# Start of the superstep window and the transpose times in the static schedule of the fused lookup, projection and MLP kernel

A Trainium2 kernel in raw Bass, reviewed for correctness before it was run.

## The reference

~~~python
import numpy as np
import jax
import jax.numpy as jnp
def _softmax(x, axis=-1):
    return jax.nn.softmax(x, axis=axis)
def _gelu(x):
    return jax.nn.gelu(x, approximate=True)
def _silu(x):
    return jax.nn.silu(x)
def _sigmoid(x):
    return jax.nn.sigmoid(x)
def _layernorm(x, axis=-1, eps=1e-05):
    m = jnp.mean(x, axis=axis, keepdims=True)
    v = jnp.var(x, axis=axis, keepdims=True)
    return (x - m) / jnp.sqrt(v + eps)
def _scatter_add(tgt, idx, src, axis=0):
    return tgt.at[idx].add(src)
def _segment_sum(src, seg, n):
    return jax.ops.segment_sum(src, seg, n)
kernel_name = 'mk_dlrm_tower_d1_rec_r8_107fd1'
def setup_inputs(seed: int=0):
    np.random.seed(seed)
    _w = jnp.asarray
    def _rec_inputs():
        import jax
        import jax.numpy as jnp
        _tk = jax.random.key(seed)
        dense_ctx = jax.random.normal(jax.random.fold_in(_tk, 190), (2048, 16), jnp.float32)
        ids = jnp.stack([jax.random.randint(jax.random.fold_in(_tk, 200 + f), (2048,), 0, v, jnp.int32) for f, v in enumerate([125000, 1250, 1000, 1000, 1000, 1000, 1250, 1250, 1250, 1000, 1000, 1250, 1000, 125000, 12500, 1250, 1250, 12500, 125000, 1000, 1250, 1000, 12500, 12500, 1250, 1250, 1000, 1250, 1250, 1250, 1250, 1250, 12500, 1250, 1000, 1250, 1000, 12500, 12500])], axis=1)
        tbl_0 = 0.05 * jax.random.normal(jax.random.fold_in(_tk, 500 + 0), (125000, 64), jnp.float32)
        tbl_1 = 0.05 * jax.random.normal(jax.random.fold_in(_tk, 500 + 1), (1250, 64), jnp.float32)
        tbl_2 = 0.05 * jax.random.normal(jax.random.fold_in(_tk, 500 + 2), (1000, 64), jnp.float32)
        tbl_3 = 0.05 * jax.random.normal(jax.random.fold_in(_tk, 500 + 3), (1000, 64), jnp.float32)
        tbl_4 = 0.05 * jax.random.normal(jax.random.fold_in(_tk, 500 + 4), (1000, 64), jnp.float32)
        tbl_5 = 0.05 * jax.random.normal(jax.random.fold_in(_tk, 500 + 5), (1000, 64), jnp.float32)
        tbl_6 = 0.05 * jax.random.normal(jax.random.fold_in(_tk, 500 + 6), (1250, 64), jnp.float32)
        tbl_7 = 0.05 * jax.random.normal(jax.random.fold_in(_tk, 500 + 7), (1250, 64), jnp.float32)
        tbl_8 = 0.05 * jax.random.normal(jax.random.fold_in(_tk, 500 + 8), (1250, 64), jnp.float32)
        tbl_9 = 0.05 * jax.random.normal(jax.random.fold_in(_tk, 500 + 9), (1000, 64), jnp.float32)
        tbl_10 = 0.05 * jax.random.normal(jax.random.fold_in(_tk, 500 + 10), (1000, 64), jnp.float32)
        tbl_11 = 0.05 * jax.random.normal(jax.random.fold_in(_tk, 500 + 11), (1250, 64), jnp.float32)
        tbl_12 = 0.05 * jax.random.normal(jax.random.fold_in(_tk, 500 + 12), (1000, 64), jnp.float32)
        tbl_13 = 0.05 * jax.random.normal(jax.random.fold_in(_tk, 500 + 13), (125000, 64), jnp.float32)
        tbl_14 = 0.05 * jax.random.normal(jax.random.fold_in(_tk, 500 + 14), (12500, 64), jnp.float32)
        tbl_15 = 0.05 * jax.random.normal(jax.random.fold_in(_tk, 500 + 15), (1250, 64), jnp.float32)
        tbl_16 = 0.05 * jax.random.normal(jax.random.fold_in(_tk, 500 + 16), (1250, 64), jnp.float32)
        tbl_17 = 0.05 * jax.random.normal(jax.random.fold_in(_tk, 500 + 17), (12500, 64), jnp.float32)
        tbl_18 = 0.05 * jax.random.normal(jax.random.fold_in(_tk, 500 + 18), (125000, 64), jnp.float32)
        tbl_19 = 0.05 * jax.random.normal(jax.random.fold_in(_tk, 500 + 19), (1000, 64), jnp.float32)
        tbl_20 = 0.05 * jax.random.normal(jax.random.fold_in(_tk, 500 + 20), (1250, 64), jnp.float32)
        tbl_21 = 0.05 * jax.random.normal(jax.random.fold_in(_tk, 500 + 21), (1000, 64), jnp.float32)
        tbl_22 = 0.05 * jax.random.normal(jax.random.fold_in(_tk, 500 + 22), (12500, 64), jnp.float32)
        tbl_23 = 0.05 * jax.random.normal(jax.random.fold_in(_tk, 500 + 23), (12500, 64), jnp.float32)
        tbl_24 = 0.05 * jax.random.normal(jax.random.fold_in(_tk, 500 + 24), (1250, 64), jnp.float32)
        tbl_25 = 0.05 * jax.random.normal(jax.random.fold_in(_tk, 500 + 25), (1250, 64), jnp.float32)
        tbl_26 = 0.05 * jax.random.normal(jax.random.fold_in(_tk, 500 + 26), (1000, 64), jnp.float32)
        tbl_27 = 0.05 * jax.random.normal(jax.random.fold_in(_tk, 500 + 27), (1250, 64), jnp.float32)
        tbl_28 = 0.05 * jax.random.normal(jax.random.fold_in(_tk, 500 + 28), (1250, 64), jnp.float32)
        tbl_29 = 0.05 * jax.random.normal(jax.random.fold_in(_tk, 500 + 29), (1250, 64), jnp.float32)
        tbl_30 = 0.05 * jax.random.normal(jax.random.fold_in(_tk, 500 + 30), (1250, 64), jnp.float32)
        tbl_31 = 0.05 * jax.random.normal(jax.random.fold_in(_tk, 500 + 31), (1250, 64), jnp.float32)
        tbl_32 = 0.05 * jax.random.normal(jax.random.fold_in(_tk, 500 + 32), (12500, 64), jnp.float32)
        tbl_33 = 0.05 * jax.random.normal(jax.random.fold_in(_tk, 500 + 33), (1250, 64), jnp.float32)
        tbl_34 = 0.05 * jax.random.normal(jax.random.fold_in(_tk, 500 + 34), (1000, 64), jnp.float32)
        tbl_35 = 0.05 * jax.random.normal(jax.random.fold_in(_tk, 500 + 35), (1250, 64), jnp.float32)
        tbl_36 = 0.05 * jax.random.normal(jax.random.fold_in(_tk, 500 + 36), (1000, 64), jnp.float32)
        tbl_37 = 0.05 * jax.random.normal(jax.random.fold_in(_tk, 500 + 37), (12500, 64), jnp.float32)
        tbl_38 = 0.05 * jax.random.normal(jax.random.fold_in(_tk, 500 + 38), (12500, 64), jnp.float32)
        _rk = jax.random.fold_in(_tk, 7)
        W_top1 = 0.0833333 * jax.random.normal(jax.random.fold_in(_tk, 801), (144, 512), jnp.float32)
        W_top2 = 0.0441942 * jax.random.normal(jax.random.fold_in(_tk, 802), (512, 256), jnp.float32)
        W_top3 = 0.0625 * jax.random.normal(jax.random.fold_in(_tk, 803), (256, 1), jnp.float32)
        b_top1 = jnp.zeros((512,), jnp.float32)
        b_top2 = jnp.zeros((256,), jnp.float32)
        return (dense_ctx, ids, tbl_0, tbl_1, tbl_2, tbl_3, tbl_4, tbl_5, tbl_6, tbl_7, tbl_8, tbl_9, tbl_10, tbl_11, tbl_12, tbl_13, tbl_14, tbl_15, tbl_16, tbl_17, tbl_18, tbl_19, tbl_20, tbl_21, tbl_22, tbl_23, tbl_24, tbl_25, tbl_26, tbl_27, tbl_28, tbl_29, tbl_30, tbl_31, tbl_32, tbl_33, tbl_34, tbl_35, tbl_36, tbl_37, tbl_38, W_top1, b_top1, W_top2, b_top2, W_top3)
    dense_ctx, ids, tbl_0, tbl_1, tbl_2, tbl_3, tbl_4, tbl_5, tbl_6, tbl_7, tbl_8, tbl_9, tbl_10, tbl_11, tbl_12, tbl_13, tbl_14, tbl_15, tbl_16, tbl_17, tbl_18, tbl_19, tbl_20, tbl_21, tbl_22, tbl_23, tbl_24, tbl_25, tbl_26, tbl_27, tbl_28, tbl_29, tbl_30, tbl_31, tbl_32, tbl_33, tbl_34, tbl_35, tbl_36, tbl_37, tbl_38, W_top1, b_top1, W_top2, b_top2, W_top3 = _rec_inputs()
    def _L0_rec_setup():
        import jax, jax.numpy as jnp
        import numpy as np
        B, F, E, UNITS = (1024, 39, 64, 128)
        key = jax.random.key(seed)
        k1, k2 = jax.random.split(key)
        embeds = jax.random.normal(k1, (B, F, E), dtype=jnp.float32)
        inner_w = jax.random.normal(k2, (UNITS, F), dtype=jnp.float32) * (2.0 / (UNITS + F)) ** 0.5
        return {'embeds': embeds, 'inner_w': inner_w}
    _L0_rec_all = _L0_rec_setup()
    _L0_rec_in = {k: v for k, v in _L0_rec_all.items() if k in ('inner_w',)}
    del _L0_rec_all
    return {'dense_ctx': dense_ctx, 'ids': ids, 'tbl_0': tbl_0, 'tbl_1': tbl_1, 'tbl_2': tbl_2, 'tbl_3': tbl_3, 'tbl_4': tbl_4, 'tbl_5': tbl_5, 'tbl_6': tbl_6, 'tbl_7': tbl_7, 'tbl_8': tbl_8, 'tbl_9': tbl_9, 'tbl_10': tbl_10, 'tbl_11': tbl_11, 'tbl_12': tbl_12, 'tbl_13': tbl_13, 'tbl_14': tbl_14, 'tbl_15': tbl_15, 'tbl_16': tbl_16, 'tbl_17': tbl_17, 'tbl_18': tbl_18, 'tbl_19': tbl_19, 'tbl_20': tbl_20, 'tbl_21': tbl_21, 'tbl_22': tbl_22, 'tbl_23': tbl_23, 'tbl_24': tbl_24, 'tbl_25': tbl_25, 'tbl_26': tbl_26, 'tbl_27': tbl_27, 'tbl_28': tbl_28, 'tbl_29': tbl_29, 'tbl_30': tbl_30, 'tbl_31': tbl_31, 'tbl_32': tbl_32, 'tbl_33': tbl_33, 'tbl_34': tbl_34, 'tbl_35': tbl_35, 'tbl_36': tbl_36, 'tbl_37': tbl_37, 'tbl_38': tbl_38, 'W_top1': W_top1, 'b_top1': b_top1, 'W_top2': W_top2, 'b_top2': b_top2, 'W_top3': W_top3, 'L0_rec_inner_w': _L0_rec_in['inner_w']}
def reference(dense_ctx, ids, tbl_0, tbl_1, tbl_2, tbl_3, tbl_4, tbl_5, tbl_6, tbl_7, tbl_8, tbl_9, tbl_10, tbl_11, tbl_12, tbl_13, tbl_14, tbl_15, tbl_16, tbl_17, tbl_18, tbl_19, tbl_20, tbl_21, tbl_22, tbl_23, tbl_24, tbl_25, tbl_26, tbl_27, tbl_28, tbl_29, tbl_30, tbl_31, tbl_32, tbl_33, tbl_34, tbl_35, tbl_36, tbl_37, tbl_38, W_top1, b_top1, W_top2, b_top2, W_top3, L0_rec_inner_w):
    import jax
    import jax.numpy as jnp
    def _L0_rec_ref(embeds, inner_w):
        import jax, jax.numpy as jnp
        import numpy as np
        B, F, E, UNITS = (1024, 39, 64, 128)
        delta = jnp.einsum('uf,bfe->bue', inner_w, embeds)
        lp = jnp.sum(delta * delta, axis=-1)
        return lp
    e = jnp.stack([tbl_0[ids[:, 0]], tbl_1[ids[:, 1]], tbl_2[ids[:, 2]], tbl_3[ids[:, 3]], tbl_4[ids[:, 4]], tbl_5[ids[:, 5]], tbl_6[ids[:, 6]], tbl_7[ids[:, 7]], tbl_8[ids[:, 8]], tbl_9[ids[:, 9]], tbl_10[ids[:, 10]], tbl_11[ids[:, 11]], tbl_12[ids[:, 12]], tbl_13[ids[:, 13]], tbl_14[ids[:, 14]], tbl_15[ids[:, 15]], tbl_16[ids[:, 16]], tbl_17[ids[:, 17]], tbl_18[ids[:, 18]], tbl_19[ids[:, 19]], tbl_20[ids[:, 20]], tbl_21[ids[:, 21]], tbl_22[ids[:, 22]], tbl_23[ids[:, 23]], tbl_24[ids[:, 24]], tbl_25[ids[:, 25]], tbl_26[ids[:, 26]], tbl_27[ids[:, 27]], tbl_28[ids[:, 28]], tbl_29[ids[:, 29]], tbl_30[ids[:, 30]], tbl_31[ids[:, 31]], tbl_32[ids[:, 32]], tbl_33[ids[:, 33]], tbl_34[ids[:, 34]], tbl_35[ids[:, 35]], tbl_36[ids[:, 36]], tbl_37[ids[:, 37]], tbl_38[ids[:, 38]]], axis=1)
    z = _L0_rec_ref(e, L0_rec_inner_w)
    z = z.reshape(z.shape[0], -1)
    h = jnp.concatenate([z, dense_ctx], axis=1)
    h = jnp.maximum(h @ W_top1 + b_top1, 0.0)
    h = jnp.maximum(h @ W_top2 + b_top2, 0.0)
    y = h @ W_top3
    return y
_drawn_inputs = setup_inputs
def setup_inputs(seed=0):
    import zlib
    import numpy as np
    out = dict(_drawn_inputs(seed))
    spreads = {'b_top1': (0.0, 0.344), 'b_top2': (0.0, 0.1)}
    factors = {'tbl_0': 7.667,
     'tbl_1': 6.316,
     'tbl_2': 7.191,
     'tbl_3': 8.0,
     'tbl_4': 6.245,
     'tbl_5': 7.473,
     'tbl_6': 6.799,
     'tbl_7': 6.71,
     'tbl_8': 6.822,
     'tbl_9': 7.213,
     'tbl_10': 6.627,
     'tbl_11': 7.554,
     'tbl_12': 7.503,
     'tbl_13': 8.0,
     'tbl_14': 7.05,
     'tbl_15': 6.046,
     'tbl_16': 6.225,
     'tbl_17': 7.23,
     'tbl_18': 6.545,
     'tbl_19': 8.0,
     'tbl_20': 6.564,
     'tbl_21': 7.459,
     'tbl_22': 6.405,
     'tbl_23': 6.855,
     'tbl_24': 6.506,
     'tbl_25': 7.432,
     'tbl_26': 6.481,
     'tbl_27': 5.987,
     'tbl_28': 7.94,
     'tbl_29': 6.66,
     'tbl_30': 8.0,
     'tbl_31': 6.829,
     'tbl_32': 7.129,
     'tbl_33': 6.942,
     'tbl_34': 6.631,
     'tbl_35': 7.569,
     'tbl_36': 6.833,
     'tbl_37': 7.87,
     'tbl_38': 7.973}
    for name, (base, spread) in spreads.items():
        noise = np.random.default_rng([zlib.crc32(name.encode()), seed]).standard_normal(out[name].shape)
        drawn = base * np.exp(spread * noise) if base else spread * noise
        out[name] = jnp.asarray(drawn.astype(out[name].dtype))
    for name, factor in factors.items():
        out[name] = (out[name] * factor).astype(out[name].dtype)
    return out
~~~

## The kernel before

This version deadlocked:

~~~text
DeadlockException: Deadlock detected!
simulate(): machine quiescent with 6 timeline(s) still parked — deadlock:
  core 0 I-225: parked on SemWait { wait: SyncWait { sync_type: semaphore, id: 146, ant_name: Some("projected"), wait_mode: sem_ge_imm, wait_value: Some(15), wait_reg: None }, receive_overhead_ns: 0 }
  core 0 I-4838: parked on SemWait { wait: SyncWait { sync_type: semaphore, id: 136, ant_name: Some("xh_ready"), wait_mode: sem_ge_reg, wait_value: None, wait_reg: Some("DVE_tmp_4835") }, receive_overhead_ns: 7 }
  core 0 I-4840: parked on DeviceAcquire { device: Engine { engine: DVE, component: WAIT_STAGE }, role: OTHER, parts: DeviceParts { mask: 65535, mode: 0 } }
  core 0 I-5521: parked on SemWait { wait: SyncWait { sync_type: semaphore, id: 135, ant_name: Some("turned_up"), wait_mode: sem_ge_reg, wait_value: None, wait_reg: Some("Pool_tmp_1668") }, receive_overhead_ns: 8 }
  core 0 I-5525: parked on SemWait { wait: SyncWait { sync_type: semaphore, id: 134, ant_name: Some("filled"), wait_mode: sem_ge_reg, wait_value: None, wait_reg: Some("PE_tmp_2456") }, receive_overhead_ns: 12 }
  core 0 I-5551: parked on SemWait { wait: SyncWait { sync_type: semaphore, id: 135, ant_name: Some("turned_up"), wait_mode: sem_ge_reg, wait_value: None, wait_reg: Some("Activation_tmp_3904") }, receive_overhead_ns: 4 }
  Core 0: PE waits for DVE, DVE waits for ACT, ACT waits for PE.
  The program has branches, so an instruction said to be still to come may never run.
[cut]
~~~

~~~python
from contextlib import ExitStack
import concourse.bass as bass
import numpy as np
from concourse import mybir
F32 = mybir.dt.float32
BF16 = mybir.dt.bfloat16
F16 = mybir.dt.float16
F32R = mybir.dt.float32r
I32 = mybir.dt.int32
ALU = mybir.AluOpType
ACT = mybir.ActivationFunctionType
AX = mybir.AxisListType
P = 128
B, F, E, U = 2048, 39, 64, 128
D, H1, H2 = 16, 512, 256
TB = 128
NB = 2 * TB
STEPS = B // NB
KP = 125
PAIR_CH = [8] * 6 + [10]
PAIRS = len(PAIR_CH)
N_ONEHOT = 2 * PAIRS
MAX_CH = max(PAIR_CH)
PARTS = 3
J = 3
EG = 22
PITCH = J * EG
KT = J * F
UNITS = EG // 2
ORDER = [(u, j) for u in range(UNITS) for j in range(J) if 2 * u + 1 + EG * j < E]
QUADS = len(ORDER) // 2
FIRST_OF_UNIT = [min(n for n, o in enumerate(ORDER) if o[0] == u) for u in range(UNITS)] + [E // 2]
XR = 4
XS = 3
MOVES = 3 * J
SQ = 2
OHR = 2
STAGES = 4
HALVES = (slice(0, 4), slice(4, N_ONEHOT))
JOBS = [
    ("look", (0, 0), -0.9), ("look", (0, 1), -0.8), ("mlp", 0, 3), ("look", (1, 0), 3.5),
    ("look", (1, 1), 4.5), ("mlp", 1, 6.5), ("look", (2, 0), 7), ("look", (2, 1), 7),
    ("mlp", 2, 9.5), ("look", (3, 0), 10), ("look", (3, 1), 10.5), ("mlp", 3, 11.5),
    ("look", (4, 0), 12), ("look", (4, 1), 12.5), ("look", (5, 0), 13.5), ("look", (5, 1), 13.5),
    ("look", (6, 0), 15.5), ("look", (6, 1), 17),
]
assert len(JOBS) % 2 == 0
LEAD = 5.2
START = -6
TURN_AT = [2 * u - LEAD for u in range(UNITS)]
TURN_LAG = 0.2
HIGH_LAG = -0.1
LOW_LAG = 0.5
PAIR_AT = [2 * u + 0.6 * j for u, j in ORDER]
QUAD_AT = [PAIR_AT[2 * q + 1] + 0.6 for q in range(QUADS)]
SQUARE_LAG = 0.1
ADD_LAG = 0.6
JOB_LAG = 0.4
FILL_LAG = 0.6
READ_LAG = -0.2
HOT_LEAD = 2.7
HOT_AT = [at - HOT_LEAD for kind, what, at in JOBS if kind == "look" and what[1] == 0]
CAST_AT = max(HOT_AT) + 1
def mlp_jobs(s):
    for n, (kind, part, at) in enumerate(JOBS):
        if kind == "mlp":
            yield n, max(at, EG - 0.6) if part >= 2 and isinstance(s, int) and s == STEPS - 1 else at
def last_in_ring(n, ring, slot):
    return max(m for m in range(n) if m % ring == slot)
def timetable(rows, s):
    steps = [(at + k * EG, k, name, n) for k in (-1, 0, 1) for at, name, n in rows(s + k)
             if START <= at + k * EG < START + EG]
    return [step[1:] for step in sorted(steps, key=lambda step: step[0])]
LOOKS = 2 * PAIRS
MLP_READS = [2, 4, 6, 7]
MLPS = MLP_READS[-1]
def build(nc, tables, ids, ids_by_field, dense_t, w_t, w1, b1, w2, b2, w3, out):
    with ExitStack() as ctx:
        def sb(name, shape, dt):
            return ctx.enter_context(nc.sbuf_tensor(name, shape, dt))
        def pb(name, shape, dt):
            return ctx.enter_context(nc.psum_tensor(name, shape, dt))
        def sem(name):
            return ctx.enter_context(nc.semaphore(name))
        x_all = sb("x_all", [P, 4, F * PITCH], F32)
        x = [x_all[:, k, :] for k in range(4)]
        x_slots = [t.rearrange("p (f c) -> p f c", c=PITCH) for t in x]
        stage = [x_all[0:KP, 2:4, :].rearrange("p k c -> p (k c)")[:, k * 2 * MAX_CH * E:][:, 0:2 * ch * E]
                 .rearrange("p (q c e) -> p q c e", q=2, c=ch)
                 for k, ch in [(n % STAGES, ch) for n, ch in enumerate(PAIR_CH)]]
        idx = [sb(f"idx{k}", [P, F], I32) for k in range(4)]
        idb = sb("idb", [KP, N_ONEHOT, NB], I32)
        idh = sb("idh", [KP, N_ONEHOT, NB], F16)
        onehot = [sb(f"onehot{k}", [KP, MAX_CH, 2, NB], BF16) for k in range(OHR)]
        table = [sb(f"table{k}", [KP, 2, ch, PARTS, E], BF16) for k, ch in enumerate(PAIR_CH)]
        row_no = {ch: sb(f"row_no{ch}", [KP, ch], F32) for ch in sorted(set(PAIR_CH))}
        xh = sb("xh", [KT, XR, 2, NB], F32R)
        xl = sb("xl", [KT, XR, 2, NB], F32R)
        xs = [sb(f"xs{k}", [3 * F, J, 2, NB], F32R) for k in range(XS)]
        w3t = sb("w3t", [3 * F, U], F32)
        wh3 = sb("wh3", [3 * F, U], F32R)
        ws = sb("ws", [3 * F, U], F32R)
        ident = sb("ident", [P, P], F32)
        ones = sb("ones", [P, P], F32)
        sq = [sb(f"sq{k}", [P, 4 * NB], F32) for k in range(SQ)]
        acc_all = sb("acc_all", [P, 2, 4 * NB], F32)
        acc = [acc_all[:, k, :] for k in range(2)]
        z = [sb(f"z{k}", [P, NB], F32) for k in range(2)]
        dense = sb("dense", [P, B], F32R)
        dense_f = acc_all[0:D, :, :].rearrange("p k c -> p (k c)")
        y = [sb(f"y{k}", [1, NB], F32) for k in range(2)]
        w1z = sb("w1z", [P, H1], F32)
        w1d = sb("w1d", [P, H1], F32R)
        w2s = sb("w2s", [P, H1 // P, H2], F32)
        w3s = sb("w3s", [P, H2 // P], F32)
        b1s = sb("b1s", [P, H1 // P], F32)
        b2s = sb("b2s", [P, H2 // P], F32)
        h1 = sb("h1", [P, H1 // P, NB], F32)
        w1d_f = h1[0:D, 0:2, :].rearrange("p k c -> p (k c)")
        h2 = sb("h2", [P, H2 // P, NB], F32)
        delta = [pb(f"delta{k}", [P, 4 * NB], F32) for k in range(2)]
        turned = [pb(f"turned{k}", [P, 2, 2, TB], F32) for k in range(2)]
        side = [pb(f"side{k}", [P, 512], F32) for k in range(2)]
        idx_in = [sem(f"idx_in{k}") for k in range(4)]
        gathered = [sem(f"gathered{k}") for k in range(4)]
        idb_in = [sem(f"idb_in{half}") for half in range(2)]
        tables_in = [sem(f"tables_in{k}") for k in range(PAIRS)]
        wj_in = sem("wj_in")
        mlp_in = sem("mlp_in")
        rest_in = sem("rest_in")
        stored = [sem(f"stored{k}") for k in range(2)]
        pads_zero = sem("pads_zero")
        ones_set = sem("ones_set")
        dense_zero = sem("dense_zero")
        ident_set = sem("ident_set")
        rows_set = sem("rows_set")
        part1 = sem("part1")
        rest1 = sem("rest1")
        part2 = sem("part2")
        split = sem("split")
        cast = sem("cast")
        hot = sem("hot")
        looked = sem("looked")
        filled = sem("filled")
        turned_up = sem("turned_up")
        xh_ready = sem("xh_ready")
        xl_ready = sem("xl_ready")
        dense_high = sem("dense_high")
        dense_low = sem("dense_low")
        stacked = [sem(f"stacked{k}") for k in range(XS)]
        w_high = sem("w_high")
        w_low = sem("w_low")
        w_ready = sem("w_ready")
        projected = sem("projected")
        squared = sem("squared")
        summed = sem("summed")
        z_ready = sem("z_ready")
        mlp_done = sem("mlp_done")
        mlp_read = sem("mlp_read")
        out_row = out.rearrange("b o -> o b")
        at_units = lambda s: s * UNITS
        at_quads = lambda s: s * QUADS
        at_sums = lambda s: s * (QUADS - 1)
        at_looks = lambda s: (s + 1) * LOOKS
        at_pairs = lambda s: (s + 1) * PAIRS
        at_mlps = lambda s: (s - 1) * 4
        at_reads = lambda s: (s - 1) * MLPS
        def at_stack(s, u):
            uses = len(range(u % XS, UNITS, XS))
            return (s * uses + u // XS + 1) * (16 * MOVES)
        def in_range(s, first=0, last=STEPS - 1):
            return not isinstance(s, int) or first <= s <= last
        def wait(eng, semaphore, value):
            if not isinstance(value, int) or value > 0:
                eng.wait_ge(semaphore, value)
        def supersteps(eng, step, first, last):
            assert (last - first) % 2 == 1
            with eng.Fori(0, (last - first + 1) // 2) as i:
                for k in range(2):
                    step(i * 2 + (first + k), (first + k) % 2)
        with nc.Block() as block:
            @block.sync
            def _(sp):
                def load_idx(s, k):
                    sp.dma_start(idx[k][:, :], ids[bass.ds((s * 2 + k % 2) * TB, TB), :]).then_inc(idx_in[k], 16)
                def load_idb(s):
                    for half, fields in enumerate(HALVES):
                        src = ids_by_field[fields, bass.ds(s * NB, NB)]
                        sp.dma_start(idb[:, fields, :], src.partition_broadcast(KP)).then_inc(idb_in[half], 16)
                load_idx(0, 0)
                load_idx(0, 1)
                load_idb(0)
                for k, ch in enumerate(PAIR_CH):
                    if k >= STAGES:
                        sp.wait_ge(split, k - STAGES + 1)
                    for q in range(2):
                        sp.dma_start(stage[k][:, q, :, :], tables[2 * k + q].rearrange("(p c) e -> p c e", c=ch)).then_inc(tables_in[k], 16)
                    if k == STAGES - 1:
                        sp.dma_start(dense_f[:, :], dense_t).then_inc(mlp_in, 16)
                        sp.dma_start(w1d_f[:, :], w1[P:P + D, :]).then_inc(mlp_in, 16)
                        for c in range(3):
                            sp.dma_start(w3t[c * F:(c + 1) * F, :], w_t).then_inc(wj_in, 16)
                load_idx(1, 2)
                load_idx(1, 3)
                sp.wait_ge(cast, 2)
                load_idb(1)
                sp.dma_start(w1z[:, :], w1[0:P, :]).then_inc(rest_in, 16)
                sp.dma_start(w2s[:, :, :], w2.rearrange("(k p) n -> p k n", p=P)).then_inc(rest_in, 16)
                with nc.allow_non_contiguous_dma(reason="small vectors, once"):
                    sp.dma_start(w3s[:, :], w3.rearrange("(k p) o -> p (k o)", p=P)).then_inc(rest_in, 16)
                    sp.dma_start(b1s[:, :], b1.rearrange("(k p) -> p k", p=P)).then_inc(stored[0], 16)
                    sp.dma_start(b2s[:, :], b2.rearrange("(k p) -> p k", p=P)).then_inc(stored[1], 16)
                def restack(s, u):
                    if u >= XS or not (isinstance(s, int) and s == 0):
                        last = u - XS if u >= XS else last_in_ring(UNITS, XS, u % XS)
                        sp.wait_ge(projected, at_quads(s if u >= XS else s - 1) + (FIRST_OF_UNIT[last + 1] - 1) // 2 + 1)
                    to = xs[u % XS]
                    for ready, half, copies in ((xh_ready, xh, (0, 2)), (xl_ready, xl, (1,))):
                        sp.wait_ge(ready, at_units(s) + u + 1)
                        for c in copies:
                            for j in range(J):
                                sp.dma_start(to[c * F:(c + 1) * F, j, :, :].bitcast(F32),
                                             half[j:KT:J, u % XR, :, :].bitcast(F32)).then_inc(stacked[u % XS], 16)
                def step(s, p, ids_too=True):
                    for u in range(UNITS):
                        restack(s, u)
                        if u == 1 and ids_too:
                            for k in (2 * p, 2 * p + 1):
                                sp.wait_ge(gathered[k], (s - p + 2) * (8 * (F - N_ONEHOT)))
                                load_idx(s + 2, k)
                            sp.wait_ge(cast, s * 2 + 4)
                            load_idb(s + 2)
                for s in range(STEPS):
                    step(s, s % 2, s + 2 < STEPS)
                for k in range(2):
                    sp.wait_ge(stored[k], 16 + 16 * (STEPS // 2))
            @block.gpsimd
            def _(pool):
                def gather(s, p, first=False):
                    if not first:
                        pool.wait_ge(turned_up, at_units(s - 1))
                    for k in (2 * p, 2 * p + 1):
                        pool.wait_ge(idx_in[k], 16 if first else s * 8 + (16 - 8 * p))
                        if not first:
                            pool.nop(nofuse=True)
                        for f in range(N_ONEHOT, F):
                            pool.indirect_dma_start(
                                x_slots[k][:, f, 0:E], None, tables[f],
                                bass.IndirectOffsetOnAxis(idx[k][:, f:f + 1], 0),
                            ).then_inc(gathered[k], 16)
                for ch, rows in row_no.items():
                    pool.iota(rows[:, :], [[1, ch]], base=0, channel_multiplier=ch,
                              allow_small_or_imprecise_dtypes=True).then_inc(rows_set, 1)
                pool.wait_ge(ones_set, 1)
                pool.affine_select(ident[:, :], ones[:, :], [[-1, P]], ALU.is_equal, 0.0,
                                   base=0, channel_multiplier=1).then_inc(ident_set, 1)
                gather(0, 0, first=True)
                pool.wait_ge(split, PAIRS)
                gather(1, 1, first=True)
                supersteps(pool, gather, 2, STEPS - 1)
            @block.tensor
            def _(pe):
                def free_bank(s, n):
                    known = isinstance(s, int)
                    for back in range(3):
                        for m in reversed(range(n if back == 0 else len(JOBS))):
                            kind, what = JOBS[m][:2]
                            there = not known or (s - back >= 1 if kind == "mlp" else -1 <= s - back < STEPS - 1)
                            if m % 2 == n % 2 and there:
                                if kind == "look":
                                    pe.wait_ge(filled, at_looks(s - back) + 2 * what[0] + what[1] + 1)
                                else:
                                    pe.wait_ge(mlp_read, at_reads(s - back) + MLP_READS[what])
                                return
                def look_up(s, n, k, h):
                    free_bank(s, n)
                    if h == 0:
                        pe.wait_ge(hot, at_pairs(s) + k + 1)
                    if isinstance(s, int) and s == -1 and h == 0:
                        pe.wait_ge(split, k + 1)
                    for q in range(2):
                        for c in range(PAIR_CH[k]):
                            mm = pe.matmul(side[n % 2][:, q * PARTS * E:(q + 1) * PARTS * E],
                                           onehot[k % OHR][:, c, q, h * TB:(h + 1) * TB],
                                           table[k][:, q, c, :, :].rearrange("p r e -> p (r e)"),
                                           start=c == 0, stop=c == PAIR_CH[k] - 1)
                    mm.then_inc(looked, 1)
                def mlp(s, n, part, p):
                    if part == 0:
                        pe.wait_ge(z_ready, s)
                    free_bank(s, n)
                    bank = side[n % 2]
                    if part < 2:
                        for m in range(2):
                            cols = slice((2 * part + m) * P, (2 * part + m + 1) * P)
                            o = bank[:, m * NB:(m + 1) * NB]
                            pe.matmul(o, w1z[:, cols], z[1 - p][:, :], start=True, stop=False)
                            mm = pe.matmul(o, w1d[:, cols], dense[:, bass.ds((s - 1) * NB, NB)],
                                           start=False, stop=True)
                    elif part == 2:
                        for m in range(2):
                            for k in range(H1 // P):
                                if m == 0:
                                    pe.wait_ge(mlp_read, at_reads(s) + k + 1)
                                mm = pe.matmul(bank[:, m * NB:(m + 1) * NB], w2s[:, k, m * P:(m + 1) * P],
                                               h1[:, k, :], start=k == 0, stop=k == H1 // P - 1)
                    else:
                        for k in range(H2 // P):
                            pe.wait_ge(mlp_read, at_reads(s) + MLP_READS[1] + k + 1)
                            mm = pe.matmul(bank[0:1, 0:NB], w3s[:, k:k + 1], h2[:, k, :],
                                           start=k == 0, stop=k == H2 // P - 1)
                    mm.then_inc(mlp_done, 1)
                def transpose(s, u, p):
                    if u == 0:
                        for k in (2 * p, 2 * p + 1):
                            pe.wait_ge(gathered[k], (s - p + 2) * (8 * (F - N_ONEHOT)))
                        pe.wait_ge(filled, at_looks(s))
                    wait(pe, xl_ready, at_units(s) + (u - 1 if u >= 2 else 0))
                    for g in range(2):
                        for h in range(2):
                            e0 = 2 * u + g
                            mm = pe.transpose(turned[u % 2][0:KT, g, h, :], x[2 * p + h][:, e0:e0 + EG * (KT - 1) + 1:EG],
                                              ident[:, :])
                    mm.then_inc(turned_up, 1)
                def project(s, n):
                    u, j = ORDER[n]
                    if j == 0:
                        pe.wait_ge(stacked[u % XS], at_stack(s, u))
                    quad = n // 2
                    if n % 2 == 0:
                        wait(pe, squared, at_quads(s) + quad - 1)
                    mm = pe.matmul(delta[quad % 2][:, (n % 2) * 2 * NB:(n % 2 + 1) * 2 * NB], ws[:, :],
                                   xs[u % XS][:, j, :, :].rearrange("p g b -> p (g b)"), start=True, stop=True)
                    if n % 2 == 1:
                        mm.then_inc(projected, 1)
                def rows(s):
                    todo = []
                    if in_range(s):
                        todo += [(TURN_AT[u] + TURN_LAG, "transpose", u) for u in range(UNITS)]
                        todo += [(PAIR_AT[n], "project", n) for n in range(len(ORDER))]
                    if in_range(s, last=STEPS - 2):
                        todo += [(at + JOB_LAG, "look up", n) for n, (kind, _, at) in enumerate(JOBS) if kind == "look"]
                    if in_range(s, first=1, last=STEPS):
                        todo += [(at + JOB_LAG, "mlp", n) for n, at in mlp_jobs(s)]
                    return todo
                def step(s, p):
                    for k, name, n in timetable(rows, s):
                        if name == "transpose":
                            transpose(s + k, n, (p + k) % 2)
                        elif name == "project":
                            project(s + k, n)
                        elif name == "look up":
                            look_up(s + k, n, *JOBS[n][1])
                        else:
                            mlp(s + k, n, JOBS[n][1], (p + k) % 2)
                pe.wait_ge(ident_set, 1)
                for n, (kind, what, _) in enumerate(JOBS):
                    if kind == "look":
                        look_up(-1, n, *what)
                pe.wait_ge(pads_zero, 2)
                pe.wait_ge(w_ready, 2)
                step(-1, 1)
                step(0, 0)
                pe.wait_ge(pads_zero, 4)
                pe.wait_ge(dense_low, 4)
                pe.wait_ge(rest_in, 16 * 3)
                supersteps(pe, step, 1, STEPS - 2)
                step(STEPS - 1, 1)
                step(STEPS, 0)
            @block.scalar
            def _(act):
                def cast_ids(s, half):
                    fields = HALVES[half]
                    act.wait_ge(idb_in[half], s * 16 + 16)
                    if half == 0:
                        wait(act, hot, at_pairs(s - 1))
                    act.activation(idh[:, fields, :], idb[:, fields, :], ACT.Copy).then_inc(cast, 1)
                def free_xr(s, u):
                    if isinstance(s, int) and s == 0 and u < XR:
                        return
                    last = u - XR if u >= XR else last_in_ring(UNITS, XR, u % XR)
                    act.wait_ge(stacked[last % XS], at_stack(s if u >= XR else s - 1, last))
                def high_half(s, u):
                    act.wait_ge(turned_up, at_units(s) + u + 1)
                    free_xr(s, u)
                    act.activation(xh[:, u % XR, :, :], turned[u % 2][0:KT, :, :, :].rearrange("p g h b -> p g (h b)"),
                                   ACT.Copy).then_inc(xh_ready, 1)
                def square(s, quad, p):
                    act.wait_ge(projected, at_quads(s) + quad + 1)
                    if quad == 0:
                        to = acc[p]
                    else:
                        wait(act, summed, at_sums(s) + quad - 1 - (SQ - 1))
                        to = sq[(quad - 1) % SQ]
                    act.activation(to[:, :], delta[quad % 2][:, :], ACT.Square).then_inc(squared, 1)
                def read_mlp(s, n, part, p):
                    act.wait_ge(mlp_done, at_mlps(s) + part + 1)
                    bank = side[n % 2]
                    if part < 3:
                        to, bias = ((h1, b1s), (h1, b1s), (h2, b2s))[part]
                        for m in range(2):
                            k = 2 * part + m if part < 2 else m
                            act.activation(to[:, k, :], bank[:, m * NB:(m + 1) * NB], ACT.Relu,
                                           bias=bias[:, k:k + 1]).then_inc(mlp_read, 1)
                    else:
                        act.wait_ge(stored[1 - p], s * 8 + 8 * p)
                        act.activation(y[1 - p][:, :], bank[0:1, 0:NB], ACT.Copy).then_inc(mlp_read, 1)
                        act.wait_ge(mlp_read, at_reads(s) + MLPS)
                        act.dma_start(out_row[:, bass.ds((s - 1) * NB, NB)], y[1 - p][:, :]).then_inc(stored[1 - p], 16)
                def rows(s):
                    todo = []
                    if in_range(s):
                        todo += [(TURN_AT[u] + HIGH_LAG, "high half", u) for u in range(UNITS)]
                        todo += [(QUAD_AT[q] + SQUARE_LAG, "square", q) for q in range(QUADS)]
                    if in_range(s, first=1, last=STEPS):
                        todo += [(at + JOB_LAG + READ_LAG, "read mlp", n) for n, at in mlp_jobs(s)]
                    if in_range(s, last=STEPS - 2):
                        todo += [(CAST_AT + 0.1 * half, "cast ids", half) for half in range(2)]
                    return todo
                def step(s, p):
                    for k, name, n in timetable(rows, s):
                        if name == "high half":
                            high_half(s + k, n)
                        elif name == "square":
                            square(s + k, n, (p + k) % 2)
                        elif name == "read mlp":
                            read_mlp(s + k, n, JOBS[n][1], (p + k) % 2)
                        else:
                            cast_ids(s + k + 2, n)
                cast_ids(0, 0)
                cast_ids(0, 1)
                for k in range(PAIRS + 1):
                    if k < PAIRS:
                        act.wait_ge(tables_in[k], 32)
                        act.activation(table[k][:, :, :, 0, :], stage[k], ACT.Copy).then_inc(part1, 1)
                    if k:
                        act.wait_ge(rest1, k)
                        act.activation(table[k - 1][:, :, :, 1, :], stage[k - 1], ACT.Copy).then_inc(part2, 1)
                    if k == STAGES - 1:
                        act.wait_ge(wj_in, 16 * 3)
                        act.activation(wh3[:, :], w3t[:, :], ACT.Copy).then_inc(w_high, 1)
                        act.activation(ws[0:64, :], w3t[0:64, :], ACT.Copy).then_inc(w_ready, 1)
                        act.wait_ge(mlp_in, 32)
                        act.wait_ge(dense_zero, 2)
                        act.activation(dense[0:D, :], dense_f[:, :], ACT.Copy).then_inc(dense_high, 1)
                        act.activation(dense[64:64 + D, :], dense_f[:, :], ACT.Copy).then_inc(dense_high, 1)
                        act.activation(w1d[0:D, :], w1d_f[:, :], ACT.Copy).then_inc(dense_high, 1)
                        act.activation(w1d[32:32 + D, :], w1d_f[:, :], ACT.Copy).then_inc(dense_high, 1)
                act.wait_ge(w_low, 1)
                act.activation(ws[64:2 * F, :], w3t[64:2 * F, :], ACT.Copy).then_inc(w_ready, 1)
                act.wait_ge(dense_low, 2)
                act.activation(dense[96:96 + D, :], dense[32:32 + D, :].bitcast(F32), ACT.Copy).then_inc(dense_low, 1)
                act.activation(w1d[96:96 + D, :], w1d[64:64 + D, :].bitcast(F32), ACT.Copy).then_inc(dense_low, 1)
                cast_ids(1, 0)
                cast_ids(1, 1)
                step(-1, 1)
                step(0, 0)
                for k in range(2):
                    act.wait_ge(stored[k], 16)
                supersteps(act, step, 1, STEPS - 2)
                step(STEPS - 1, 1)
                step(STEPS, 0)
            @block.vector
            def _(dve):
                def make_hot(s, k):
                    dve.wait_ge(cast, (s + 1) * 2 + (1 if 2 * k + 2 <= HALVES[0].stop else 2))
                    if k >= OHR:
                        dve.wait_ge(looked, at_looks(s) + 2 * (k - OHR) + 2)
                    elif not (isinstance(s, int) and s == -1):
                        dve.wait_ge(looked, at_looks(s - 1) + 2 * last_in_ring(PAIRS, OHR, k) + 2)
                    ch = PAIR_CH[k]
                    for c in range(ch):
                        ins = dve.tensor_scalar(onehot[k % OHR][:, c, :, :], idh[:, 2 * k:2 * k + 2, :],
                                                row_no[ch][:, c:c + 1], None, ALU.is_equal)
                    ins.then_inc(hot, 1)
                def low_half(s, u):
                    dve.wait_ge(xh_ready, at_units(s) + u + 1)
                    dve.tensor_tensor(xl[:, u % XR, :, :], turned[u % 2][0:KT, :, :, :].rearrange("p g h b -> p g (h b)"),
                                      xh[:, u % XR, :, :].bitcast(F32), ALU.subtract).then_inc(xl_ready, 1)
                def fill(s, n, k, h, p):
                    dve.wait_ge(looked, at_looks(s) + 2 * k + h + 1)
                    parts = side[n % 2][:, 0:2 * PARTS * E].rearrange("p (q r e) -> p q e r", q=2, r=PARTS)
                    dve.tensor_reduce(x_slots[2 * p + h][:, 2 * k:2 * k + 2, 0:E], parts, AX.X, ALU.add).then_inc(filled, 1)
                def add(s, quad, p):
                    if quad == 0:
                        return
                    dve.wait_ge(squared, at_quads(s) + quad + 1)
                    if quad > 1:
                        dve.wait_ge(summed, at_sums(s) + quad - 1)
                    dve.tensor_tensor(acc[p][:, :], acc[p][:, :], sq[(quad - 1) % SQ][:, :], ALU.add).then_inc(summed, 1)
                    if quad == QUADS - 1:
                        dve.wait_ge(summed, at_sums(s) + quad)
                        dve.tensor_reduce(z[p][:, :], acc[p][:, :].rearrange("p (e b) -> p b e", e=4), AX.X,
                                          ALU.add).then_inc(z_ready, 1)
                def rows(s):
                    todo = []
                    if in_range(s):
                        todo += [(TURN_AT[u] + LOW_LAG, "low half", u) for u in range(UNITS)]
                        todo += [(QUAD_AT[q] + ADD_LAG, "add", q) for q in range(QUADS)]
                    if in_range(s, last=STEPS - 2):
                        todo += [(at + FILL_LAG, "fill", n) for n, (kind, _, at) in enumerate(JOBS) if kind == "look"]
                        todo += [(HOT_AT[k], "make hot", k) for k in range(PAIRS)]
                    return todo
                def step(s, p):
                    for k, name, n in timetable(rows, s):
                        if name == "low half":
                            low_half(s + k, n)
                        elif name == "add":
                            add(s + k, n, (p + k) % 2)
                        elif name == "fill":
                            fill(s + k, n, *JOBS[n][1], (p + k + 1) % 2)
                        else:
                            make_hot(s + k, n)
                dve.memset(ones[:, :], 1.0).then_inc(ones_set, 1)
                for t in x_slots[0:2]:
                    dve.memset(t[:, :, E:PITCH], 0.0).then_inc(pads_zero, 1)
                dve.memset(w1d[:, :].bitcast(F32), 0.0).then_inc(dense_zero, 1)
                dve.memset(dense[:, :].bitcast(F32), 0.0).then_inc(dense_zero, 1)
                dve.wait_ge(rows_set, len(row_no))
                make_hot(-1, 0)
                make_hot(-1, 1)
                def fill_first(pair):
                    for n, (kind, what, _) in enumerate(JOBS):
                        if kind == "look" and what[0] == pair:
                            fill(-1, n, *what, 0)
                for k in range(PAIRS + 1):
                    if k < PAIRS:
                        dve.wait_ge(part1, k + 1)
                        dve.tensor_tensor(stage[k], stage[k], table[k][:, :, :, 0, :], ALU.subtract).then_inc(rest1, 1)
                    if k:
                        dve.wait_ge(part2, k)
                        dve.tensor_tensor(table[k - 1][:, :, :, 2, :], stage[k - 1], table[k - 1][:, :, :, 1, :],
                                          ALU.subtract).then_inc(split, 1)
                    if k == PAIRS - 2:
                        dve.wait_ge(w_high, 1)
                        dve.tensor_tensor(ws[64:3 * F, :], w3t[64:3 * F, :], wh3[64:3 * F, :].bitcast(F32), ALU.subtract).then_inc(w_low, 1)
                        dve.wait_ge(dense_high, 4)
                        dve.tensor_tensor(dense[32:32 + D, :], dense_f[:, :], dense[0:D, :].bitcast(F32), ALU.subtract).then_inc(dense_low, 1)
                        dve.tensor_tensor(w1d[64:64 + D, :], w1d_f[:, :], w1d[0:D, :].bitcast(F32), ALU.subtract).then_inc(dense_low, 1)
                    if k >= 2:
                        fill_first(k - 2)
                        if k < PAIRS:
                            make_hot(-1, k)
                fill_first(PAIRS - 1)
                dve.wait_ge(split, PAIRS)
                for t in x_slots[2:4]:
                    dve.memset(t[:, :, E:PITCH], 0.0).then_inc(pads_zero, 1)
                step(-1, 1)
                step(0, 0)
                supersteps(dve, step, 1, STEPS - 2)
                step(STEPS - 1, 1)
                step(STEPS, 0)
def kernel(**inputs):
    import concourse.bacc as bacc
    from concourse.bass_utils import run_bass_kernel_spmd as run
    nc = bacc.Bacc("TRN2", target_bir_lowering=False, num_devices=1)
    arrays = {}
    def put(name, a):
        a = np.ascontiguousarray(a)
        arrays[name] = a
        return nc.dram_tensor(name, a.shape, mybir.dt.from_np(a.dtype), kind="ExternalInput").ap()
    small = []
    for ch in PAIR_CH:
        small += [f for f in range(F) if inputs[f"tbl_{f}"].shape[0] == KP * ch and f not in small][:2]
    slots = small + [f for f in range(F) if f not in small]
    ids = np.asarray(inputs["ids"])
    tables = [put(f"tbl_{f}", inputs[f"tbl_{f}"]) for f in slots]
    args = [
        put("ids", ids[:, slots]),
        put("ids_by_field", ids[:, small].T),
        put("dense_t", np.asarray(inputs["dense_ctx"]).T),
        put("w_t", np.asarray(inputs["L0_rec_inner_w"])[:, slots].T),
    ]
    args += [put(n, inputs[n]) for n in ("W_top1", "b_top1", "W_top2", "b_top2", "W_top3")]
    out = nc.dram_tensor("out", (B, 1), F32, kind="ExternalOutput").ap()
    build(nc, tables, *args, out)
    r = run(nc, [arrays], core_ids=[0])
    return r.results[0]["out"]
~~~

## The change

The change removes the cycle in which PE waited in the first transpose for the last lookup fills, while DVE sat in a low half before those fills. The first transpose of a superstep moves later, after the previous step's last `fill`. The window starts at -4, so that the lookup and fill of `(6, 1)` stay in their own step. PE, ACT and DVE sort their work from the same times, so the three instruction streams should stay consistent.

~~~diff
--- before.py
+++ after.py
@@ -45,10 +45,10 @@
     ("look", (6, 0), 15.5), ("look", (6, 1), 17),
 ]
 assert len(JOBS) % 2 == 0
 LEAD = 5.2
-START = -6
-TURN_AT = [2 * u - LEAD for u in range(UNITS)]
+START = -4
+TURN_AT = [max(2 * u - LEAD, 0.3 * u - 3.6) for u in range(UNITS)]
 TURN_LAG = 0.2
 HIGH_LAG = -0.1
 LOW_LAG = 0.5
 PAIR_AT = [2 * u + 0.6 * j for u, j in ORDER]
~~~

## The check

The check is the build for the chip, then a run in the instruction-level simulator with its race detector on. The run must end, and the outputs must be finite and agree with the reference within bounds. The ways it can end:

A. it passes
B. a data race: two accesses to the same memory (SBUF, PSUM or DRAM) that nothing orders, a PSUM bank conflict among them
C. a semaphore race: a wait that different increments can meet, or an increment or clear that is not ordered with a wait and can change what the wait sees
D. deadlock or hang: instructions wait on each other for ever, whether the build finds the cycle, the simulator stops, or the run times out
E. NaN or inf turns up in an output or on the way
F. wrong values: finite, but they differ from the reference by more than the check allows
G. a read of memory that was never written or still holds another tile's data, or an access out of bounds
H. the build refuses the kernel: no space, an operand or instruction that the hardware rules do not allow, or a check of the builder such as low-precision accumulation
I. the chip stops the program with an error

## The review, before the run

**The changed times.** `TURN_AT` changes only for u=0, from -5.2 to -3.6; u=1 keeps -3.2. The window is now [-4, 18).
- The last fill, at 17.6, stays in step s-1.
- Transpose 0 runs at -3.4 and low half 0 at -3.1, so the reported PE/DVE/ACT cycle is gone.
- Pair 27 sits at exactly 18.0. It is excluded at k=0 and included at k=-1, so it is emitted once.

**Order across engines.** With ACT shifted by about 0.35 and DVE by about 0.15, the waits go forward in time.
- Among the tightest is `make_hot` k=5 at 10.8, against lookup (3,1) at 10.9. It closes no cycle.
- Restack u=0 needs quad 14 of s-1 (PE, -2.8), and project 0 runs at 0.

**Safe.**
- `turned`: `xl_ready` covers both banks, across the step boundary too.
- `delta`: `squared` at `at_quads(s) + quad - 1` frees the right buffer.
- `side`: `free_bank` follows JOBS order, which still matches the sorted order.
- `xh`, `xl`, `xs`: `stacked` and `projected` give the right reuse.
- `onehot`, `idh`, `idb`, `idx`: ordered by `looked`, `hot`, `cast` and `gathered`.
- `acc[p]`: the z reduction of s-2 reaches ACT through `z_ready`, `mlp_done` and the MLP read of step s-1.
- PSUM takes 4+2+2 = 8 banks. Pads are zeroed before use, and the split numerics are unchanged.

**Least trusted: the `sq` ring.** Squares 1..15 write `sq[(quad - 1) % SQ]` with `SQ = 2`.
- That is 15 uses per step, an odd number. Quad 15 uses slot 14 % 2 = 0, and quad 1 of the next step uses slot 0 again.
- The guard is `wait(act, summed, at_sums(s) + quad - 1 - (SQ - 1))`. For quad 1 it gives 15s - 1, or 14 at s=1.
- The 14th increment is add 14, which read `sq[1]`. Add 15, which reads `sq[0]`, is the 15th. The formula suits a ring length that divides 15, and 2 does not.

Could another chain order add(s-1, 15) before square(s, 1)?
- On DVE, add 15 stands at 21.8 - 22 = -0.2, after low half 2 at -0.7.
- ACT reaches square 1 at 2.7. Its latest news of DVE comes from high half 4, through transpose 4, which waits for low halves 0..2 only.
- Project 3 adds `stacked` for unit 1, which implies low half 1. Lookups 0 and 1 add `hot` of pair 0 and the old fills.
- The first wait that covers add 15 is `pe.wait_ge(z_ready, s)` in MLP part 0, at PE 3.4. ACT reads that part at 3.2, after square 1.

So an ACT write and a DVE read of `sq[0]` are unordered, first at s=1. The old deadlock stopped before this point. Simulated timing probably puts the add first, but no semaphore demands it.

**A second fault, later.** ACT's rows include `cast ids` under `in_range(s, last=STEPS - 2)` and call `cast_ids(s + k + 2, n)`.
- The time 13.8 falls at k=0, and the loop runs s=1..6, so s=6 calls `cast_ids(8, 0)`.
- That waits for `idb_in[0]` to reach 8·16+16 = 144.
- SP calls `load_idb` for 0, 1 and 2..7, eight loads of 16, or 128 in all. The wait can never be met.
- ACT stops in step 6, and the other engines follow. If the race is not reported, the run ends as a deadlock.

A pass is therefore nearly excluded. The question is which fault is reported first. The race arises on the first loop trip and the hang on the third, at s=6. A detector that credits a wait only with the increments its value requires reports the race. One that credits every increment already landed may miss it.

Chances: A 2%, B 52%, C 2%, D 39%, E 1%, F 1%, G 1%, H 1%, I 1%.

Forecast: B

## The result

The version failed with a data race.

~~~text
RaceCondition: Single-core race (core 0)
WRITE(sq0) without proper synchronization with prior op READ(sq0) which is DVE instruction #207, but this WRITE is only synchronized with DVE instructions through #204.
Prior Instruction I-4892 : DVE TensorTensor wait:S[summed]>=R[DVE_tmp_4889] out=[dt.float32@acc_all_set:[[2048, 128], [1, 1024]]] in=[dt.float32@acc_all_set:[[2048, 128], [1, 1024]], dt.float32@sq0_set:[[1024, 128], [1, 1024]]] op=AluOpType.add  update:S[summed]++1
Current Instruction I-3991 : ACT Activation wait:S[summed]>=R[Activation_tmp_3988] out=[dt.float32@sq0_set:[[1024, 128], [1, 1024]]] in=[dt.float32@delta1_set:[[1024, 128], [1, 1024]], 0, 1, 0] func=ActivationFunctionType.Square  update:S[squared]++1
~~~

## The repair

A later version passed the same check. Against the failing version:

~~~diff
--- before.py
+++ after.py
@@ -221,17 +221,18 @@
                             for j in range(J):
                                 sp.dma_start(to[c * F:(c + 1) * F, j, :, :].bitcast(F32),
                                              half[j:KT:J, u % XR, :, :].bitcast(F32)).then_inc(stacked[u % XS], 16)
-                def step(s, p, ids_too=True):
+                def step(s, p):
                     for u in range(UNITS):
                         restack(s, u)
-                        if u == 1 and ids_too:
+                        if u == 1 and s < STEPS - 2:
                             for k in (2 * p, 2 * p + 1):
                                 sp.wait_ge(gathered[k], (s - p + 2) * (8 * (F - N_ONEHOT)))
                                 load_idx(s + 2, k)
+                        if u == 1 and s < STEPS - 1:
                             sp.wait_ge(cast, s * 2 + 4)
-                            load_idb(s + 2)
+                            load_idb(min(s + 2, STEPS - 1))
                 for s in range(STEPS):
-                    step(s, s % 2, s + 2 < STEPS)
+                    step(s, s % 2)
                 for k in range(2):
                     sp.wait_ge(stored[k], 16 + 16 * (STEPS // 2))
             @block.gpsimd
@@ -391,7 +392,7 @@
                         to = acc[p]
                     else:
                         wait(act, summed, at_sums(s) + quad - 1 - (SQ - 1))
-                        to = sq[(quad - 1) % SQ]
+                        to = sq[(p + quad - 1) % SQ]
                     act.activation(to[:, :], delta[quad % 2][:, :], ACT.Square).then_inc(squared, 1)
                 def read_mlp(s, n, part, p):
                     act.wait_ge(mlp_done, at_mlps(s) + part + 1)
@@ -487,7 +488,7 @@
                     dve.wait_ge(squared, at_quads(s) + quad + 1)
                     if quad > 1:
                         dve.wait_ge(summed, at_sums(s) + quad - 1)
-                    dve.tensor_tensor(acc[p][:, :], acc[p][:, :], sq[(quad - 1) % SQ][:, :], ALU.add).then_inc(summed, 1)
+                    dve.tensor_tensor(acc[p][:, :], acc[p][:, :], sq[(p + quad - 1) % SQ][:, :], ALU.add).then_inc(summed, 1)
                     if quad == QUADS - 1:
                         dve.wait_ge(summed, at_sums(s) + quad)
                         dve.tensor_reduce(z[p][:, :], acc[p][:, :].rearrange("p (e b) -> p b e", e=4), AX.X,
~~~

## Which parts matter

Each of these was run through the same check:

- only the part of the repair at lines 231 to 234 (from `sp.wait_ge(cast, s * 2 + 4)`) of the failing version: was refused by the build ("IndexError: For AP AP { tensor: Py(0x7f61f611d9e0), offset: Int(0), ap: BoxedI64Pairs([[39, 2048], [1, 39]]), const_val: None, runtime_checks: RuntimeChecks(None), dep_tracking_offset: None }, index DynSlice(start=2048, size=128, step=1), with start_max=2048, for dimension 0 is out of range [0, 2048). This range may be overly conservative - you can refine it with nc.s_assert_within/ge/le() /   line 182, in build: @block.sync /   line 235, in _: step(s, s % 2)")
- only the part of the repair at lines 394 to 394 (from `to = sq[(quad - 1) % SQ]`) of the failing version: failed with a data race ("RaceCondition: Single-core race (core 0) / READ(sq0) without proper synchronization with prior op WRITE(sq0) which is Activation instruction #66, but this READ is only synchronized with Activation instructions through #63. / Prior Instruction I-4001 : ACT Activation wait:S[summed]>=R[Activation_tmp_3986] out=[dt.float32@sq0_set:[[1024, 128], [1, 1024]]] in=[dt.float32@delta0_set:[[1024, 128], [1, 1024]], 0, 1, 0] func=ActivationFunctionType.Square  update:S[squared]++1")
- only the part of the repair at lines 490 to 490 (from `dve.tensor_tensor(acc[p][:, :], acc[p][:, :], sq[(quad - 1) % SQ][:, :`) of the failing version: failed with a data race, as before
- the repair without its part at lines 224 to 227 (from `def step(s, p, ids_too=True):`) of the failing version: was refused by the build ("IndexError: For AP AP { tensor: Py(0x7fc597c159e0), offset: Int(0), ap: BoxedI64Pairs([[39, 2048], [1, 39]]), const_val: None, runtime_checks: RuntimeChecks(None), dep_tracking_offset: None }, index DynSlice(start=2048, size=128, step=1), with start_max=2048, for dimension 0 is out of range [0, 2048). This range may be overly conservative - you can refine it with nc.s_assert_within/ge/le() /   line 182, in build: @block.sync /   line 235, in _: step(s, s % 2)")
- the repair without its part at lines 394 to 394 (from `to = sq[(quad - 1) % SQ]`) of the failing version: failed with a data race, as before
- the repair without its part at lines 490 to 490 (from `dve.tensor_tensor(acc[p][:, :], acc[p][:, :], sq[(quad - 1) % SQ][:, :`) of the failing version: failed with a data race ("RaceCondition: Single-core race (core 0) / READ(sq0) without proper synchronization with prior op WRITE(sq0) which is Activation instruction #66, but this READ is only synchronized with Activation instructions through #63. / Prior Instruction I-4004 : ACT Activation wait:S[summed]>=R[Activation_tmp_3989] out=[dt.float32@sq0_set:[[1024, 128], [1, 1024]]] in=[dt.float32@delta0_set:[[1024, 128], [1, 1024]], 0, 1, 0] func=ActivationFunctionType.Square  update:S[squared]++1")

## Why

**The fault.** ACT's `square` writes `to = sq[(quad - 1) % SQ]`, and DVE's `add` reads the same slot. ORDER has 32 pairs, so QUADS is 16. Quads 1 to 15 use the ring, which is 15 uses per step, and `SQ = 2`. Quad 15 uses slot 14 % 2 = 0, and quad 1 of the next step uses slot 0 again. Two consecutive uses share a slot.

The guard is `wait(act, summed, at_sums(s) + quad - 1 - (SQ - 1))`, that is 15s + quad - 2.
- For quad 3 and up it covers the add two uses back, which read the same slot.
- For quad 2 it gives 15s, which is enough.
- For quad 1 it gives 15s - 1, which covers add 14 of the previous step. Add 15, the last reader of `sq[0]`, is one increment further.

**The message, counted out.** Count DVE's data instructions from 1, leaving out waits.
- The prologue has 96, `step(-1, 1)` has none and `step(0, 0)` has 95, so the first loop trip (s=1) starts at 192.
- `make_hot` of pair 0 takes 192 to 199. Low half 0 is 200, add 13 of step 0 is 201, low half 1 is 202 and add 14 is 203.
- Low half 2 is 204, the fills of lookups (0, 0) and (0, 1) are 205 and 206, and add 15 of step 0 is 207.

The tool names #207 as the reader and #204 as the last DVE instruction known to the writer. ACT knows of low half 2 because high half 4 stands just before square 1, and transpose 4 waits for `xl_ready` through low half 2. Nothing carries add 15 to ACT by then. The writer reads `delta1` and writes `sq0`, so it is an odd quad. Only quad 1 lacks a sufficient guard.

**The effect of the change.** The `sq` lines are the same in the version before. There SP was parked on `projected` at 15, which is restack of unit 0 in step 1, so step 0 never reached quad 15. The new times let the run reach an old fault.

**What removes it.** Both lines that use `sq[(p + quad - 1) % SQ]` are needed. `p` is the parity of s, so quad 15 of step s uses slot p and quad 1 of step s+1 uses slot 1 - p. The slots now alternate across the boundary. The value 15s - 1 covers add 14, which is then the last reader of the slot that quad 1 writes. For quad 2, 15s covers add 15. This is a cure: the semaphore now orders every reuse.

The runs agree. Without the ACT line, or with only the DVE line, the race stayed as before. With only the ACT line, or without the DVE line, the two engines disagree about the slot. By the same kind of count, ACT #66 is square 2 of step 1, which writes `sq0`, and #63 is square 1, the one that add 1 waits for while it still reads `sq0`.

**The SP edit.** It does not cure the race: with it and the DVE line in place, the race remained. By arithmetic it closes a separate hang. In the loop, s=6 calls `cast_ids(8, 0)`, which waits for `idb_in[0]` at 144. Eight loads give 128. The edit makes nine loads, the last repeating step 7, and that gives 144.

**Not settled.** The hang itself appeared in no run. Both `sq` lines with the old SP code were not run. The two partial SP edits were refused because `load_idx` reached start 2048, which shows only that the pieces of that edit depend on each other.

## On a chip

The harm is possible on a chip: if DVE is late, add 15 reads squares of the next step from `sq[0]` and that batch's z is wrong without any error. This rests on the code and on the Trainium skill's "Trainium Architecture — The Big Picture", which calls unsynchronised concurrent access to the same memory by independent engines a real hazard; how often the timing would go wrong is not shown.

## The review in hindsight

The review named the fault and the letter. Two steps decided it. The first was the count "That is 15 uses per step, an odd number", set against a guard of 15s - 1 for quad 1. The second was the search for any other chain from DVE to ACT. It found that ACT's latest news came through high half 4 and "transpose 4, which waits for low halves 0..2 only". Counted out, low half 2 is DVE #204, the very limit the tool reported, and add 15 is #207, on the trip s=1 that the review gave.

It also worked out the later hang, 128 against 144, and placed it behind the race by trip number, which is sound. It left one detail unworked: high half 4 and square 1 both stand at about 2.7 on ACT, and which goes first rests on floating-point rounding. The conclusion holds either way, since neither order reaches add 15. No real flaw.

## What to carry to other kernels

When a ring of buffers runs on across loop trips, check whether the uses per trip divide by the ring length. If they do not, an index that restarts each trip comes back to a slot after fewer uses than the ring length, while a guard that counts uses continuously assumes the full length; with two slots and 15 uses it protects the other slot. Change the index on the writer and the reader together; the runs here show that one side alone still races. After a deadlock is removed, examine the code that the old run never reached, including unchanged lines.
